# A change to a kernel

A Trainium2 kernel in Tile for eight cores. Each change is traced through the code before it is run; then its result is given, and at the end why.

## The inputs

From the reference program:

~~~python
kernel_name = 'mk_sandwich_d1_jaxref_r8_333c8b'
~~~

The reference program's inputs, by name, type and shape, before any split over the cores:

~~~text
L0_attn_hidden_states: bfloat16 [2, 1024, 512]
L0_attn_Wq: bfloat16 [512, 4096]
L0_attn_Wk: bfloat16 [512, 1024]
L0_attn_Wv: bfloat16 [512, 1024]
L0_attn_Wo: bfloat16 [4096, 512]
L0_ffn_w1: bfloat16 [1376, 512]
L0_ffn_w2: bfloat16 [1376, 512]
L0_ffn_w3: bfloat16 [512, 1376]
~~~

## The kernel

This version passes the check below. Lines that stand in the diff are not repeated here, as marked.

~~~python
import math
import numpy as np
import ml_dtypes
from concourse import mybir, bass
from concourse.kernels.custom_comms.mesh import tile_mesh_allgather_device, tile_mesh_alltoall_device
F32 = mybir.dt.float32
BF = mybir.dt.bfloat16
FP16 = mybir.dt.float16
I16 = mybir.dt.int16
AF = mybir.ActivationFunctionType
OP = mybir.AluOpType
AX = mybir.AxisListType
GROUPS = [list(range(8))]
NT = 1024
CODE = [-1.0, -0.6961928009986877, -0.5250730514526367, -0.39491748809814453, -0.28444138169288635,
        -0.18477343022823334, -0.09105003625154495, 0.0, 0.07958029955625534, 0.16093020141124725,
        0.24611230194568634, 0.33791524171829224, 0.44070982933044434, 0.5626170039176941,
        0.7229568362236023, 1.0]
SCALE = 1.0 / math.sqrt(128.0)
EPS = 1e-5
def input_shard_spec():
    g = ("core_b", "hbm")
    all8 = ("core_a", "core_b", "hbm")
    return {
        "L0_attn_Wq": (None, g),
        "L0_attn_Wk": (None, g),
        "L0_attn_Wv": (None, g),
        "L0_attn_Wo": (g, None),
        "L0_ffn_w1": (all8, None),
        "L0_ffn_w2": (all8, None),
        "L0_ffn_w3": (all8, None),
    }
def _tables():
    bf = ml_dtypes.bfloat16
    half = np.arange(64, dtype=np.float32)
    inv = 1.0 / 10000.0 ** (2.0 * half / 128)
    fr = np.arange(NT, dtype=np.float32)[None, :] * np.concatenate([inv, inv])[:, None]
    cos = np.cos(fr)
    sin = np.sin(fr)
    sin[64:] *= -1.0
    cs = np.stack([cos, sin], axis=1).reshape(128, 2, 2, 512).transpose(0, 2, 1, 3).reshape(128, 2048)
    p = np.arange(128)[:, None]
    a = np.arange(64)[None, :]
# ... lines 44 to 62 stand in the diff
        v = t[:].bitcast(dt)[0:shape[0], 0:m]
        if len(shape) == 3:
            v = v.rearrange("p (a b) -> p a b", a=shape[1])
# ... lines 66 to 71 stand in the diff
    with (
        nc.allow_low_precision("bf16 operands"),
        tc.sbuf_pool(name="const", bufs=1) as cp,
        tc.sbuf_pool(name="big", bufs=1) as big,
        tc.sbuf_pool(name="w2", bufs=2) as w2,
        tc.sbuf_pool(name="w3", bufs=3) as w3,
        tc.psum_pool(name="ps", bufs=1) as ps,
    ):
        nc.scalar.preload_act_table_set("natural_log_exp_and_others")
        k.cp, k.big, k.w2, k.w3, k.ps = cp, big, w2, w3, ps
        setup(tc, k, ins, outs)
        run(tc, k, False)
        flag = nc.values_load(k.bad[0:1, 0:1], min_val=0, max_val=128)
        with tc.If(flag > 0):
            load_x(nc, k)
            run(tc, k, True)
def setup(tc, k, ins, outs):
    nc = tc.nc
    cp, big = k.cp, k.big
    k.out = outs[0][:, :, :]
    k.x = ins["L0_attn_hidden_states"][:, :, :]
    small, cs, bias = _tables()
    t_small = nc.inline_tensor(small, name="tabsmall")
    t_cs = nc.inline_tensor(cs, name="tabcs")
    k.t_bias = nc.inline_tensor(bias, name="tabbias")
    tab = cp.tile([128, 512], BF, name="tab")
    k.wkv = cp.tile([128, 4, 512], BF, name="wkv")
    k.wq = cp.tile([128, 4, 1024], BF, name="wq")
# ... lines 100 to 106 stand in the diff
    xv = k.x.rearrange("b (c p) d -> b c p d", p=128)
    wq = ins["L0_attn_Wq"][:, :].rearrange("(k p) n -> p k n", p=128)
    k.xsrc = xv[bass.ds(b, 1)]
    def ldx(c, n=1):
        nc.sync.dma_start(out=k.x0[c // 4][:, c % 4:c % 4 + n, :],
                          in_=xv[bass.ds(b, 1), c:c + n, :, :].rearrange("o c p d -> p (o c) d"))
    nc.scalar.dma_start(out=tab[:], in_=t_small[:, :])
    ldx(0)
    ldx(1)
    ldx(2, 2)
    nc.scalar.dma_start(out=k.wkv[:, :, 256:512], in_=ins["L0_attn_Wv"][:, :].rearrange("(k p) n -> p k n", p=128))
    nc.scalar.dma_start(out=k.wkv[:, :, 0:256], in_=ins["L0_attn_Wk"][:, :].rearrange("(k p) n -> p k n", p=128))
    tv = t_cs[:, :].rearrange("p (h t f) -> p h t f", h=2, t=2)
    nc.sync.dma_start(out=k.tcs[0][:], in_=tv[:, 0])
    nc.sync.dma_start(out=k.wq[:, :, 0:512], in_=wq[:, :, 0:512])
    ldx(4, 4)
    nc.sync.dma_start(out=k.wq[:, :, 512:1024], in_=wq[:, :, 512:1024])
# ... lines 124 to 149 stand in the diff
NFN = 88064
def nf4_load(tc, k, ins):
    nc = tc.nc
    q = k.n([128, NFW], BF)
    nc.gpsimd.memset(q[:, 2048:NFW], 0.0)
    f1 = ins["L0_ffn_w1"][:, :].flatten()
    f2 = ins["L0_ffn_w2"][:, :].flatten()
    f3 = ins["L0_ffn_w3"][:, :].flatten()
    nc.sync.dma_start(out=q[0:43, 0:2048], in_=f1.rearrange("(p f) -> p f", f=2048))
    nc.sync.dma_start(out=q[43:86, 0:2048], in_=f2.rearrange("(p f) -> p f", f=2048))
    nc.sync.dma_start(out=q[86:128, 0:2048], in_=f3[0:42 * 2048].rearrange("(p f) -> p f", f=2048))
    nc.sync.dma_start(out=q[0:32, 2048:NFW], in_=f3[42 * 2048:NFN].rearrange("(p f) -> p f", f=64))
    return q
def nf4_steps(tc, k):
    nc = tc.nc
    big, w2 = k.big, k.w2
    W, N, NB = NFW, NFN, 33
    q = k.nq
    q3 = q.rearrange("p (b s) -> p b s", s=64)
    am = big.tile([128, NB], F32, name="nfam")
    nc.vector.tensor_reduce(out=am[:], in_=q3, axis=AX.X, op=OP.max, apply_absolute_value=True)
    yield
    rec = big.tile([128, NB], F32, name="nfrec")
    nc.vector.scalar_tensor_tensor(out=rec[:], in0=am[:], scalar=0.0, in1=am[:], op0=OP.is_equal, op1=OP.add)
    nc.vector.reciprocal(rec[:], rec[:])
    nc.vector.tensor_scalar(rec[:], rec[:], 32000.0, None, OP.mult)
    n16 = k.n([128, W], I16)
    nc.vector.tensor_tensor(out=n16.rearrange("p (b s) -> p b s", s=64), in0=q3,
                            in1=rec[:].unsqueeze(2).to_broadcast([128, NB, 64]), op=OP.mult)
    yield
    c16 = [float(np.float16(c)) for c in CODE]
    acc = k.n([128, W], FP16)
    first = True
    for i in range(1, 16):
        bound = float((np.float32(CODE[i - 1]) + np.float32(CODE[i])) * np.float32(0.5)) * 32000.0
        if i >= 8:
            op, d = OP.is_gt, c16[i] - c16[i - 1]
        else:
            op, d = OP.is_le, c16[i - 1] - c16[i]
        if first:
            nc.vector.tensor_scalar(acc, n16, bound, d, op, OP.mult)
            first = False
        else:
            t = k.n([128, W], FP16)
            nc.vector.tensor_scalar(t, n16, bound, d, op, OP.mult)
            nc.vector.tensor_tensor(out=acc, in0=acc, in1=t, op=OP.add)
        yield
    dq = q
    nc.vector.tensor_tensor(out=dq.rearrange("p (b s) -> p b s", s=64),
                            in0=acc.rearrange("p (b s) -> p b s", s=64),
                            in1=am[:].unsqueeze(2).to_broadcast([128, NB, 64]), op=OP.mult)
    scr = nc.dram_tensor("nfscr", [3 * N], BF)[:]
    nc.sync.dma_start(out=scr[0:128 * 2048].rearrange("(p f) -> p f", f=2048), in_=dq[:, 0:2048])
    nc.sync.dma_start(out=scr[128 * 2048:3 * N].rearrange("(p f) -> p f", f=64), in_=dq[0:32, 2048:W])
    w12 = k.n([86, 4, 512], BF)
    w3n = k.n([64, 1376], BF)
    nc.sync.dma_start(out=w12, in_=scr[0:2 * N].rearrange("(t p f) -> p t f", p=86, f=512))
    nc.sync.dma_start(out=w3n, in_=scr[2 * N:3 * N].rearrange("(p f) -> p f", f=1376))
    k.w12, k.w3n = w12, w3n
    yield
def nf4_gather(tc, k):
    nc = tc.nc
    big = k.big
# ... lines 213 to 224 stand in the diff
    m3 = mine[:, 1376:2080].rearrange("p (j d) -> p j d", d=64)
    nc.scalar.activation(m3[:, 0:10, :], pt[:, 0:10, :], AF.Copy)
    nc.scalar.activation(m3[0:96, 10, :], pt[0:96, 10, :], AF.Copy)
    nc.vector.memset(m3[96:128, 10, :], 0.0)
# ... lines 229 to 251 stand in the diff
def load_x(nc, k):
    k.x0 = [k.w2.tile([128, 4, 512], BF, name="x4", bufs=2) for _ in range(2)]
    for hf in range(2):
        nc.sync.dma_start(out=k.x0[hf][:], in_=k.xsrc[:, hf * 4:hf * 4 + 4].rearrange("o c p d -> p (o c) d"))
class Run:
    def __init__(self, tc, k, safe):
        self.tc, self.k, self.nc, self.safe = tc, k, tc.nc, safe
        nc = self.nc
        def bt(shape, dt, name):
            return k.big.tile(shape, dt, name=name)
        self.kr = bt([128, 2, NT + 64], BF, "kr")
# ... lines 263 to 285 stand in the diff
    def norm(self, hf):
        k, nc = self.k, self.nc
        xnT = k.w2.tile([128, 4, 512], BF, name="xnT", bufs=2)
        self.xnT[hf] = xnT
        V, Vs = self.V, self.Vs
# ... lines 291 to 305 stand in the diff
            nc.scalar.activation(V[:, c, :], pv[:, 0:256], AF.Copy)
# ... lines 307 to 374 stand in the diff
            nc.vector.tensor_tensor(out=m2[64:128, :], in0=kb[0:64, :], in1=sn[0:64, :], op=OP.mult)
            krs = kr[:, kv, 64 + t0:64 + t0 + 512]
# ... lines 377 to 404 stand in the diff
        xnT = self.xnT[hf]
        qc = k.w2.tile([128, 4, 512], BF, name="qc")
        qs = k.w2.tile([128, 4, 512], BF, name="qs")
# ... lines 408 to 432 stand in the diff
        qc, qs, qt = self.q[hf, kv]
        if kv == 0 and cl == 0:
# ... lines 435 to 505 stand in the diff
    tile_mesh_allgather_device(tc, every[:], mine[:], "R P F -> S P R F", replica_groups=GROUPS)
    bad = k.w3.tile([1, 1], F32, name="fbad")
    nc.vector.tensor_reduce(out=bad[:], in_=every[:].rearrange("p r f -> p (r f)"), axis=AX.X, op=OP.max)
    k.bad = k.w3.tile([1, 1], mybir.dt.int32, name="fint")
    nc.vector.tensor_copy(k.bad[:], bad[:])
# ... lines 511 to 609 stand in the diff
~~~

## The check

Each version is built for the chip and then run in the instruction-level simulator with its race detector on. The run must end, and the outputs must be finite and agree with the reference within bounds. A version can fail by a data race, a semaphore race, a deadlock, NaN or inf, wrong values, a read of memory that it has not written, or a refusal by the build. The simulator fills memory that was never written with NaN and refuses most reads of bytes that still belong to an earlier tile. Tile gives a tile its slot at its first write; tiles of one tag take their slots in the order in which the code first writes them, while other ready work may be reordered; a deadlock over slots is found when the kernel is built.

## Change 1, to the kernel above

~~~diff
--- before.py
+++ after.py
@@ -44,19 +44,15 @@
     band = ((p >= a) & (p <= a + 64)).astype(np.float32)
     mk = np.concatenate([band, band], axis=1)
     mk0 = np.concatenate([band * (p >= 64), band], axis=1)
-    causal = np.concatenate([p <= a, p <= a + 64], axis=1).astype(np.float32)
+    causal = (p <= np.arange(128)[None, :]).astype(np.float32)
     small = np.concatenate([np.eye(128, dtype=np.float32), mk, mk0, causal], axis=1)
-    def wide(m):
-        return np.repeat(m.reshape(128, 2, 1, 64), 4, axis=2).reshape(128, 512)
-    bias = np.concatenate([(1.0 - wide(mk)) * -1e30, (1.0 - wide(mk0)) * -1e30], axis=1)
+    bias = np.concatenate([np.tile((1.0 - mk) * -1e30, (1, 4)), np.tile((1.0 - mk0) * -1e30, (1, 4))], axis=1)
     return small.astype(bf), cs.astype(bf), bias.astype(bf)
 class K:
-    def b(self):
-        return self.w2.tile([128, 512], BF, name="b", bufs=16)
-    def f(self):
-        return self.w2.tile([128, 512], F32, name="f", bufs=6)
+    def t(self, tag, bufs, dt=BF, n=512):
+        return self.w2.tile([128, n], dt, name=tag, bufs=bufs)
     def n(self, shape, dt):
-        t = self.w2.tile([128, 2112], BF, name="n4", bufs=5)
+        t = self.w2.tile([128, 2112], BF, name="n4", bufs=4)
         m = 1
         for v in shape[1:]:
             m *= v
@@ -66,6 +62,9 @@
         elif len(shape) == 4:
             v = v.rearrange("p (a b c) -> p a b c", a=shape[1], b=shape[2])
         return v
+    def tr(self):
+        return self.ps.tile([128, 1024], BF, name="tr", bufs=2)
+PIECES = [(0, 4), (4, 2), (6, 2)]
 def kernel(tc, ins, outs):
     nc = tc.nc
     k = K()
@@ -100,7 +99,7 @@
     k.wo = cp.tile([128, 8, 512], BF, name="wo")
     k.tcs = [cp.tile([128, 2, 512], BF, name="tcs%d" % i) for i in range(2)]
     k.x0 = [k.w2.tile([128, 4, 512], BF, name="x4", bufs=2) for _ in range(2)]
-    k.xr = cp.tile([128, 2, 512], BF, name="xr")
+    k.xr = cp.tile([128, len(PIECES), 512], BF, name="xr")
     pid = nc.sync.partition_id()
     b = nc.sync.snap(nc.s_assert_within(pid >> 2, 0, 1))
     ro = nc.sync.snap(pid * 16)
@@ -124,26 +123,23 @@
     k.nq = nf4_load(tc, k, ins)
     nc.sync.dma_start(out=k.tcs[1][:], in_=tv[:, 1])
     nc.sync.dma_start(out=k.wo[:], in_=ins["L0_attn_Wo"][:, :].rearrange("(h p) n -> p h n", p=128))
-    for hf in range(2):
+    for i, (c0, n) in enumerate(PIECES):
         for bb in range(2):
-            for c in range(4):
-                p0 = bb * 64 + c * 16
-                nc.sync.dma_start(out=k.xr[p0:p0 + 16, hf, :], in_=xv[bb, hf * 4 + c, bass.ds(ro, 16), :])
+            for c in range(n):
+                p0 = (bb * n + c) * 16
+                nc.sync.dma_start(out=k.xr[p0:p0 + 16, i, :], in_=xv[bb, c0 + c, bass.ds(ro, 16), :])
     k.cos = [t[:, 0, :] for t in k.tcs]
     k.sin = [t[:, 1, :] for t in k.tcs]
     k.id = tab[:, 0:128]
     def wide(i):
-        t = tab[:, i * 128:(i + 1) * 128].rearrange("p (b a) -> p b a", b=2)
-        return t.unsqueeze(2).to_broadcast([128, 2, 4, 64])
+        return tab[:, i * 128:(i + 1) * 128].unsqueeze(1).to_broadcast([128, 4, 128])
     k.mk, k.mk0, k.causal = wide(1), wide(2), wide(3)
     k.reset = cp.tile([128, 512], BF, name="reset")
     nc.gpsimd.memset(k.reset[:], 1.0)
     nc.gpsimd.memset(k.reset[:].rearrange("p (c t) -> p c t", t=128)[:, :, 0:1], 0.0)
     k.reset = k.reset[:]
-    k.tiny = cp.tile([128, 1], F32, name="tiny")
-    nc.vector.memset(k.tiny[:], 2.0 ** -63)
-    k.ones2 = cp.tile([128, 128], BF, name="ones2")
-    k.ones1 = cp.tile([128, 128], BF, name="ones1")
+    k.ones2 = cp.tile([128, 1], BF, name="ones2")
+    k.ones1 = cp.tile([128, 1], BF, name="ones1")
     nc.vector.memset(k.ones2[:], 2.0)
     nc.vector.memset(k.ones1[:], 1.0)
 NFW = 2112
@@ -213,12 +209,12 @@
     w12, w3n = k.w12, k.w3n
     mine = k.n([128, 2080], BF)
     for w in range(2):
-        pt = k.ps.tile([128, 4, 2, 86], BF, name="tr", bufs=1)
+        pt = k.tr()[:, 0:688].rearrange("p (a b c) -> p a b c", a=4, b=2)
         for dk in range(4):
             for r in range(2):
                 nc.tensor.transpose(pt[:, dk, r, :], w12[:, w * 2 + r, dk * 128:(dk + 1) * 128], k.id[0:86, 0:86])
-        nc.scalar.activation(mine[:, w * 688:(w + 1) * 688], pt[:].rearrange("p a b c -> p (a b c)"), AF.Copy)
-    pt = k.ps.tile([128, 11, 64], BF, name="tr", bufs=1)
+        nc.scalar.activation(mine[:, w * 688:(w + 1) * 688], pt.rearrange("p a b c -> p (a b c)"), AF.Copy)
+    pt = k.tr()[:, 0:704].rearrange("p (a b) -> p a b", a=11)
     for j in range(11):
         m = 128 if j < 10 else 96
         nc.tensor.transpose(pt[0:m, j, :], w3n[:, j * 128:j * 128 + m], k.id[0:64, 0:64])
@@ -229,23 +225,26 @@
     k.dq = big.tile([128, 8, 2080], BF, name="dqall")
     tile_mesh_allgather_device(tc, k.dq[:], mine, "R P F -> S P R F", replica_groups=GROUPS)
 def ln_stats(nc, k, src, name):
-    st = k.w3.tile([128, 6], F32, name=name + "st")
-    mv = k.w3.tile([128, 2], F32, name=name + "mv")
-    rs = k.w3.tile([128, 1], F32, name=name + "rs")
-    nc.vector.bn_stats(out=st[:], in_=src)
-    nc.vector.bn_aggr(out=mv[:], in_=st[:])
-    nc.vector.tensor_scalar(rs[:], mv[:, 1:2], EPS, None, OP.add)
-    nc.scalar.activation(rs[:], rs[:], AF.Ln)
-    nc.scalar.activation(rs[:], rs[:], AF.Exp, scale=-0.5)
+    P = src.shape[0]
+    st = k.w3.tile([128, 6], F32, name=name + "st")[0:P]
+    mv = k.w3.tile([128, 2], F32, name=name + "mv")[0:P]
+    rs = k.w3.tile([128, 1], F32, name=name + "rs")[0:P]
+    nc.vector.bn_stats(out=st, in_=src)
+    nc.vector.bn_aggr(out=mv, in_=st)
+    nc.vector.tensor_scalar(rs, mv[:, 1:2], EPS, None, OP.add)
+    nc.scalar.activation(rs, rs, AF.Ln)
+    nc.scalar.activation(rs, rs, AF.Exp, scale=-0.5)
     return mv, rs
 def psum(k, tag, bufs):
     return k.ps.tile([128, 512], F32, name=tag, bufs=bufs)
+def tr4(k):
+    return k.tr()[:, 0:512].rearrange("p (a b) -> p a b", a=4)
 def sub_max(nc, k, acc, sb):
-    pt = k.ps.tile([128, 4, 128], BF, name="tr", bufs=1)
+    pt = tr4(k)
     for i in range(4):
         nc.tensor.transpose(pt[:, i, :], sb[:, i * 128:(i + 1) * 128], k.id)
     nm = k.w3.tile([128, 4], BF, name="nm")
-    nc.vector.tensor_reduce(out=nm[:], in_=pt[:], axis=AX.X, op=OP.max, negate=True)
+    nc.vector.tensor_reduce(out=nm[:], in_=pt, axis=AX.X, op=OP.max, negate=True)
     for i in range(4):
         nc.tensor.matmul(acc[:, i * 128:(i + 1) * 128], nm[:, i:i + 1].to_broadcast([128, 128]), k.id,
                          start=False, stop=(i == 3), skip_group_check=True)
@@ -263,23 +262,21 @@
         self.krp = bt([128, 2, NT + 64], BF, "krp")
         self.kt = bt([128, 2, NT], BF, "kt")
         self.ktT = bt([128, 2, 8, 128], BF, "ktT")
-        self.E = bt([128, 2, NT], BF, "E")
+        self.E = {}
         self.V = bt([128, 8, 256], BF, "V")
         self.Vs = bt([128, 8, 256], BF, "Vs")
-        self.R = {}
         self.gk = bt([128, 2, 8, 2], F32, "gk")
         self.av = bt([128, 2, 8], F32, "av")
+        self.rk = bt([128, 2, 8], F32, "rk")
+        self.rq = bt([128, 2, 2, 4, 4], F32, "rq")
+        self.rs = bt([128, 8, 2, 4], F32, "rs")
+        self.R = {}
         self.xnT = [None, None]
+        self.q = {}
+        self.oT = {}
         if safe:
             k.nb = k.n([128, 1024], BF)
             nc.sync.dma_start(out=k.nb, in_=k.t_bias[:, :])
-        self.q = {}
-        self.oT = {}
-        self.fe = bt([128, 40], F32, "fe")
-        self.fr = bt([128, 40], F32, "fr")
-        self.nf = 0
-        nc.vector.memset(self.fe[:], 0.0)
-        nc.vector.memset(self.fr[:], 0.0)
         nc.gpsimd.memset(self.kr[:, :, 0:64], 0.0)
         nc.gpsimd.memset(self.krp[:, :, 0:64], 0.0)
         nc.gpsimd.memset(self.Vs[0:64, 0, :], 0.0)
@@ -291,15 +288,15 @@
         for cl in range(4):
             c = hf * 4 + cl
             mv, rs = ln_stats(nc, k, k.x0[hf][:, cl, :], "a")
-            xn = k.b()
-            nc.vector.tensor_scalar(xn[:], k.x0[hf][:, cl, :], mv[:, 0:1], rs[:], OP.subtract, OP.mult)
-            pt = k.ps.tile([128, 4, 128], BF, name="tr", bufs=1)
+            xn = k.t("xn", 2)
+            nc.vector.tensor_scalar(xn[:], k.x0[hf][:, cl, :], mv[:, 0:1], rs, OP.subtract, OP.mult)
+            pt = tr4(k)
             for dk in range(4):
                 nc.tensor.transpose(pt[:, dk, :], xn[:, dk * 128:(dk + 1) * 128], k.id)
-            nc.scalar.activation(xnT[:, :, cl * 128:(cl + 1) * 128], pt[:], AF.Copy)
+            nc.scalar.activation(xnT[:, :, cl * 128:(cl + 1) * 128], pt, AF.Copy)
         for cl in range(4):
             c = hf * 4 + cl
-            pv = psum(k, "pk", 1)
+            pv = psum(k, "pj", 2)
             for dk in range(4):
                 nc.tensor.matmul(pv[:, 0:256], xnT[:, dk, cl * 128:(cl + 1) * 128], k.wkv[:, dk, 256:512],
                                  start=(dk == 0), stop=(dk == 3))
@@ -307,68 +304,53 @@
             nc.vector.tensor_copy(Vs[64:128, c, :], V[0:64, c, :])
             if c < 7:
                 nc.vector.tensor_copy(Vs[0:64, c + 1, :], V[64:128, c, :])
-    def flag(self):
-        i = self.nf
-        self.nf += 1
-        return self.fe[:, i:i + 1], self.fr[:, i:i + 1]
-    def exp(self, out, in_, acc, scale=1.0):
-        if self.safe:
-            self.nc.scalar.activation(out, in_, AF.Exp, scale=scale)
-        else:
-            self.nc.scalar.activation(out, in_, AF.Exp, scale=scale, accum_out=acc)
-    def recip(self, pz, acc):
-        k, nc = self.k, self.nc
-        lz = k.f()
-        nc.scalar.activation(lz[:], pz[:], AF.Ln, bias=k.tiny[:])
-        rz = k.b()
-        if self.safe:
-            nc.scalar.activation(rz[:], lz[:], AF.Exp, scale=-1.0)
-        else:
-            nc.scalar.activation(rz[:], lz[:], AF.Exp, scale=-1.0, accum_out=acc)
-        return rz
     def keys(self, hf):
         k, nc = self.k, self.nc
         t0 = hf * 512
-        xnT, kr, krp, kt, E = self.xnT[hf], self.kr, self.krp, self.kt, self.E
+        xnT, kr, krp, kt = self.xnT[hf], self.kr, self.krp, self.kt
+        E = self.E[hf] = k.big.tile([128, 2, 512], BF, name="E")
         for kv in range(2):
-            fe, fr = self.flag()
-            pk = psum(k, "pk", 1)
+            pk = psum(k, "pj", 2)
             for dk in range(4):
                 nc.tensor.matmul(pk[:], k.wkv[:, dk, kv * 128:(kv + 1) * 128], xnT[:, dk, :],
                                  start=(dk == 0), stop=(dk == 3))
-            kb = k.b()
+            kb = k.t("kb", 2)
             nc.scalar.activation(kb[:], pk[:], AF.Copy)
             if self.safe:
                 sub_max(nc, k, pk, kb)
-            ek = k.b()
-            self.exp(ek[:], pk[:], fe)
-            ab = k.b()
+            ek = k.t("ek", 2)
+            nc.scalar.activation(ek[:], pk[:], AF.Exp)
+            ab = k.t("kx", 2)
             nc.scalar.activation(ab[:], kb[:], AF.Abs)
-            eb = k.f()
+            eb = k.t("f", 4, F32)
             nc.scalar.activation(eb[:], ab[:], AF.Exp, scale=-1.0)
             nc.scalar.activation(eb[:], eb[:], AF.Ln, bias=1.0)
             nc.vector.scalar_tensor_tensor(out=eb[:], in0=kb[:], scalar=0.0, in1=eb[:], op0=OP.min, op1=OP.subtract)
-            Gs = k.f()[:]
+            Gs = k.t("f", 4, F32)[:]
             nc.vector.tensor_tensor_scan(out=Gs, data0=k.reset, data1=eb[:], initial=0.0, op0=OP.mult, op1=OP.add)
             G3 = Gs.rearrange("p (c t) -> p c t", t=128)
             nc.vector.tensor_copy(self.gk[:, kv, hf * 4:hf * 4 + 4, :], G3[:, :, 63:128:64])
-            Gc = k.f()
+            Gc = k.t("f", 4, F32)
             nc.vector.tensor_tensor(out=Gc[:].rearrange("p (c t) -> p c t", t=128), in0=G3,
                                     in1=G3[:, :, 63:64].to_broadcast([128, 4, 128]), op=OP.subtract)
-            nc.scalar.activation(E[:, kv, t0:t0 + 512], Gc[:], AF.Exp, scale=1.0 / 16)
-            pz = psum(k, "z", 1)
-            nc.tensor.matmul(pz[:], k.ones1[:], ek[:], start=True, stop=True)
-            lz = k.f()
-            nc.scalar.activation(lz[:], pz[:], AF.Ln, bias=k.tiny[:])
-            if not self.safe:
-                jk = k.b()
-                nc.scalar.activation(jk[:], lz[:], AF.Exp, scale=-1.0, accum_out=fr)
-            nc.vector.scalar_tensor_tensor(out=lz[:], in0=Gc[:], scalar=1.0 / 16, in1=lz[:], op0=OP.mult, op1=OP.add)
-            wk = k.b()
-            nc.scalar.activation(wk[:], lz[:], AF.Exp, scale=-1.0)
+            nc.scalar.activation(E[:, kv, :], Gc[:], AF.Exp, scale=1.0 / 16)
+            wk = k.t("kx", 2)
+            nc.scalar.activation(wk[:], Gc[:], AF.Exp, scale=-1.0 / 16)
             nc.vector.tensor_tensor(out=kt[:, kv, t0:t0 + 512], in0=ek[:], in1=wk[:], op=OP.mult)
-            m1 = k.b()
-            m2 = k.b()
+            pt = k.tr()
+            zz = pt[:].bitcast(F32)[:, 256:512]
+            for i in range(4):
+                nc.tensor.matmul(zz[:, i:i + 1], ek[:, i * 128:(i + 1) * 128], k.ones1[:, 0:1], start=True, stop=True,
+                                 skip_group_check=True)
+            nc.vector.reciprocal(self.rk[:, kv, hf * 4:hf * 4 + 4], zz[:, 0:4])
+            p4 = pt[:, 0:512].rearrange("p (a b) -> p a b", a=4)
+            for i in range(4):
+                nc.tensor.transpose(p4[:, i, :], kt[:, kv, t0 + i * 128:t0 + (i + 1) * 128], k.id)
+            nc.vector.tensor_tensor(out=self.ktT[:, kv, hf * 4:hf * 4 + 4, :], in0=p4,
+                                    in1=self.rk[:, kv, hf * 4:hf * 4 + 4].unsqueeze(2).to_broadcast([128, 4, 128]),
+                                    op=OP.mult)
+            m1 = k.t("kx", 2)
+            m2 = k.t("kx", 2)
             sn = k.sin[hf]
             nc.vector.tensor_tensor(out=m1[:], in0=kb[:], in1=k.cos[hf], op=OP.mult)
             nc.vector.tensor_tensor(out=m2[0:64, :], in0=kb[64:128, :], in1=sn[64:128, :], op=OP.mult)
@@ -377,28 +359,22 @@
             nc.vector.tensor_tensor(out=krs, in0=m1[:], in1=m2[:], op=OP.add)
             nc.vector.tensor_copy(krp[0:64, kv, 64 + t0:64 + t0 + 512], krs[64:128, :])
             nc.vector.tensor_copy(krp[64:128, kv, 64 + t0:64 + t0 + 512], krs[0:64, :])
-            pt = k.ps.tile([128, 4, 128], BF, name="tr", bufs=1)
-            for i in range(4):
-                nc.tensor.transpose(pt[:, i, :], kt[:, kv, t0 + i * 128:t0 + (i + 1) * 128], k.id)
-            nc.scalar.activation(self.ktT[:, kv, hf * 4:hf * 4 + 4, :], pt[:], AF.Copy)
-    def states(self, hf):
+    def state(self, kv, c):
         k, nc = self.k, self.nc
         gk, av, R, V = self.gk, self.av, self.R, self.V
-        for c in range(hf * 4, hf * 4 + 4):
-            if c == 0:
-                continue
-            for kv in range(2):
-                d = k.w3.tile([128, 1], F32, name="dd")
-                nc.vector.tensor_tensor(out=d[:], in0=gk[:, kv, c - 1, 1:2], in1=gk[:, kv, c - 1, 0:1], op=OP.subtract)
-                nc.vector.tensor_tensor(out=d[:], in0=d[:], in1=gk[:, kv, c, 0:1], op=OP.add)
-                nc.scalar.activation(av[:, kv, c:c + 1], d[:], AF.Exp, scale=1.0 / 16)
-                pu = psum(k, "pk", 1)
-                nc.tensor.matmul(pu[:, 0:128], self.ktT[:, kv, c - 1, :], V[:, c - 1, kv * 128:(kv + 1) * 128],
-                                 start=True, stop=(c == 1))
-                if c > 1:
-                    nc.tensor.matmul(pu[:, 0:128], k.id, R[kv, c - 1][:], start=False, stop=True)
-                R[kv, c] = k.w3.tile([128, 128], BF, name="R", bufs=9)
-                nc.scalar.activation(R[kv, c][:], pu[:, 0:128], AF.Copy, scale=av[:, kv, c:c + 1])
+        if c == 0:
+            return
+        d = k.w3.tile([128, 1], F32, name="dd")
+        nc.vector.tensor_tensor(out=d[:], in0=gk[:, kv, c - 1, 1:2], in1=gk[:, kv, c - 1, 0:1], op=OP.subtract)
+        nc.vector.tensor_tensor(out=d[:], in0=d[:], in1=gk[:, kv, c, 0:1], op=OP.add)
+        nc.scalar.activation(av[:, kv, c:c + 1], d[:], AF.Exp, scale=1.0 / 16)
+        pu = psum(k, "pj", 2)
+        nc.tensor.matmul(pu[:, 0:128], self.ktT[:, kv, c - 1, :], V[:, c - 1, kv * 128:(kv + 1) * 128],
+                         start=True, stop=(c == 1))
+        if c > 1:
+            nc.tensor.matmul(pu[:, 0:128], k.id, R[kv, c - 1][:], start=False, stop=True)
+        R[kv, c] = k.w3.tile([128, 128], BF, name="R", bufs=6)
+        nc.scalar.activation(R[kv, c][:], pu[:, 0:128], AF.Copy, scale=av[:, kv, c:c + 1])
     def queries(self, hf, kv):
         k, nc = self.k, self.nc
         t0 = hf * 512
@@ -408,25 +384,24 @@
         qt = k.w2.tile([128, 4, 512], BF, name="qt")
         self.q[hf, kv] = qc, qs, qt
         for h in range(4):
-            fe, fr = self.flag()
-            pq = psum(k, "pq", 2)
+            pq = psum(k, "pj", 2)
             ch = (kv * 4 + h) * 128
             for dk in range(4):
                 nc.tensor.matmul(pq[:], k.wq[:, dk, ch:ch + 128], xnT[:, dk, :], start=(dk == 0), stop=(dk == 3))
-            qb = k.b()
+            qb = k.t("qb", 2)
             nc.scalar.activation(qb[:], pq[:], AF.Copy)
             if self.safe:
                 sub_max(nc, k, pq, qb)
-            eq = k.b()
-            self.exp(eq[:], pq[:], fe)
+            eq = k.t("eq", 2)
+            nc.scalar.activation(eq[:], pq[:], AF.Exp)
             nc.vector.tensor_tensor(out=qc[:, h, :], in0=qb[:], in1=k.cos[hf], op=OP.mult)
             nc.gpsimd.tensor_tensor(out=qs[:, h, :], in0=qb[:], in1=k.sin[hf], op=OP.mult)
-            pz = psum(k, "z", 1)
-            nc.tensor.matmul(pz[:], k.ones2[:], eq[:], start=True, stop=True)
-            rz = self.recip(pz, fr)
-            e2 = k.b()
-            nc.gpsimd.tensor_tensor(out=e2[:], in0=eq[:], in1=self.E[:, kv, t0:t0 + 512], op=OP.mult)
-            nc.vector.tensor_tensor(out=qt[:, h, :], in0=e2[:], in1=rz[:], op=OP.mult)
+            nc.gpsimd.tensor_tensor(out=qt[:, h, :], in0=eq[:], in1=self.E[hf][:, kv, :], op=OP.mult)
+            zz = k.tr()[:].bitcast(F32)
+            for i in range(4):
+                nc.tensor.matmul(zz[:, i:i + 1], eq[:, i * 128:(i + 1) * 128], k.ones2[:, 0:1], start=True, stop=True,
+                                 skip_group_check=True)
+            nc.vector.reciprocal(self.rq[:, hf, kv, h, :], zz[:, 0:4])
     def attend(self, hf, kv, cl):
         k, nc, safe = self.k, self.nc, self.safe
         kr, krp, kt, V, Vs, R = self.kr, self.krp, self.kt, self.V, self.Vs, self.R
@@ -435,71 +410,95 @@
             self.oT[hf] = k.w2.tile([128, 8, 512], BF, name="oT", bufs=1)
         oT = self.oT[hf]
         c = hf * 4 + cl
-        fe, fr = self.flag()
+        ck = slice(cl * 128, (cl + 1) * 128)
+        vv = slice(kv * 128, (kv + 1) * 128)
+        def h4(t):
+            return t.rearrange("p (h q) -> p h q", h=4)
         psS = psum(k, "s", 1)
         if safe:
             nc.tensor.matmul(psS[:], k.id, k.nb[:, 512:1024] if c == 0 else k.nb[:, 0:512],
                              start=True, stop=False, skip_group_check=True)
         for bl in range(2):
             w0 = c * 128 + bl * 64
-            o = psS[:, bl * 256:(bl + 1) * 256]
-            rc = qc[:, :, cl * 128 + bl * 64:cl * 128 + bl * 64 + 64]
-            rs_ = qs[:, :, cl * 128 + bl * 64:cl * 128 + bl * 64 + 64]
-            nc.tensor.matmul(o, kr[:, kv, w0:w0 + 128], rc, start=(not safe), stop=False, skip_group_check=True)
-            nc.tensor.matmul(o, krp[:, kv, w0:w0 + 128], rs_, start=False, stop=True, skip_group_check=True)
+            q0 = cl * 128 + bl * 64
+            o = h4(psS[:])[:, :, bl * 64:bl * 64 + 64]
+            nc.tensor.matmul(o, kr[:, kv, w0:w0 + 128], qc[:, :, q0:q0 + 64],
+                             start=(not safe), stop=False, skip_group_check=True)
+            nc.tensor.matmul(o, krp[:, kv, w0:w0 + 128], qs[:, :, q0:q0 + 64],
+                             start=False, stop=True, skip_group_check=True)
         if safe:
-            sb = k.b()
+            sb = k.t("p", 2)
             nc.scalar.activation(sb[:], psS[:], AF.Copy)
             sub_max(nc, k, psS, sb)
-        p = k.b()
-        self.exp(p[:], psS[:], fe, SCALE)
-        pm = k.b()
-        def w4(t):
-            return t.rearrange("p (b h a) -> p b h a", b=2, h=4)
-        nc.gpsimd.tensor_tensor(out=w4(pm[:]), in0=w4(p[:]), in1=k.mk0 if c == 0 else k.mk, op=OP.mult)
-        pz = psum(k, "z", 1)
-        nc.tensor.matmul(pz[:], k.ones2[:], pm[:], start=True, stop=True)
-        rz = self.recip(pz, fr)
-        pn = k.b()
-        nc.vector.tensor_tensor(out=pn[:], in0=pm[:], in1=rz[:], op=OP.mult)
-        qv = qt[:, :, cl * 128:(cl + 1) * 128].rearrange("p h (b a) -> p b h a", b=2)
-        pA = psum(k, "ao", 2)
-        nc.tensor.matmul(pA[:], kt[:, kv, c * 128:(c + 1) * 128], qv, start=True, stop=True)
-        am = k.b()
-        last = nc.vector.tensor_tensor(out=w4(am[:]), in0=w4(pA[:]), in1=k.causal, op=OP.mult)
-        pO = psum(k, "ao", 2)
-        vv = slice(kv * 128, (kv + 1) * 128)
-        nc.tensor.matmul(pO[:], V[:, c, vv], am[:], start=True, stop=False, skip_group_check=True)
-        if c > 0:
-            nc.tensor.matmul(pO[:], R[kv, c][:], qv, start=False, stop=False, skip_group_check=True)
-        nc.tensor.matmul(pO[:, 0:256], Vs[:, c, vv], pn[:, 0:256], start=False, stop=False, skip_group_check=True)
-        nc.tensor.matmul(pO[:, 256:512], V[:, c, vv], pn[:, 256:512], start=False, stop=True, skip_group_check=True)
-        ov = oT[:, kv * 4:kv * 4 + 4, cl * 128:(cl + 1) * 128].rearrange("p h (b a) -> p b h a", b=2)
-        nc.scalar.activation(ov, w4(pO[:]), AF.Copy)
+        p = k.t("p", 2)
+        nc.scalar.activation(p[:], psS[:], AF.Exp, scale=SCALE)
+        pA = psum(k, "a", 1)
+        nc.tensor.matmul(pA[:], kt[:, kv, c * 128:(c + 1) * 128], qt[:, :, ck], start=True, stop=True)
+        am = k.t("am", 2)
+        nc.vector.scalar_tensor_tensor(out=h4(am[:]), in0=h4(pA[:]), scalar=self.rk[:, kv, c:c + 1], in1=k.causal,
+                                       op0=OP.mult, op1=OP.mult)
+        pm = k.t("pm", 2)
+        nc.gpsimd.tensor_tensor(out=h4(pm[:]), in0=h4(p[:]), in1=k.mk0 if c == 0 else k.mk, op=OP.mult)
+        pg = psum(k, "og", 1)
+        for h in range(4):
+            hs = slice(h * 128, (h + 1) * 128)
+            nc.tensor.matmul(pg[:, hs], am[:, hs], V[:, c, vv], start=True, stop=(c == 0), skip_group_check=True)
+            if c > 0:
+                nc.tensor.matmul(pg[:, hs], qt[:, h, ck], R[kv, c][:], start=False, stop=True, skip_group_check=True)
+        t2 = k.t("t2", 2)
+        for h in range(4):
+            hs = slice(h * 128, (h + 1) * 128)
+            nc.scalar.activation(t2[:, hs], pg[:, hs], AF.Copy, scale=self.rq[:, hf, kv, h, cl:cl + 1])
+        pt = k.tr()
+        zz = pt[:].bitcast(F32)[:, 256:512]
+        for h in range(4):
+            hs = slice(h * 128, (h + 1) * 128)
+            nc.tensor.matmul(zz[:, h:h + 1], pm[:, hs], k.ones2[:, 0:1], start=True, stop=True, skip_group_check=True)
+        po = psum(k, "os", 1)
+        for h in range(4):
+            hs = slice(h * 128, (h + 1) * 128)
+            nc.tensor.matmul(po[0:64, hs], pm[:, h * 128:h * 128 + 64], Vs[:, c, vv], start=True, stop=True,
+                             skip_group_check=True)
+            nc.tensor.matmul(po[64:128, hs], pm[:, h * 128 + 64:h * 128 + 128], V[:, c, vv], start=True, stop=True,
+                             skip_group_check=True)
+        nc.vector.reciprocal(self.rs[:, c, kv, :], zz[:, 0:4])
+        ob = k.t("ob", 2)
+        for h in range(4):
+            hs = slice(h * 128, (h + 1) * 128)
+            last = nc.vector.scalar_tensor_tensor(out=ob[:, hs], in0=po[:, hs], scalar=self.rs[:, c, kv, h:h + 1],
+                                                  in1=t2[:, hs], op0=OP.mult, op1=OP.add)
+        for h in range(4):
+            hs = slice(h * 128, (h + 1) * 128)
+            nc.tensor.transpose(pt[:, hs], ob[:, hs], k.id)
+        nc.scalar.activation(oT[:, kv * 4:kv * 4 + 4, ck], h4(pt[:, 0:512]), AF.Copy)
         return last
-    def project(self, hf):
+    def project(self, hf, cl, part, slot):
         k, nc = self.k, self.nc
-        oT = self.oT[hf]
-        part = k.w2.tile([128, 4, 512], BF, name="x4", bufs=2)
-        for cl in range(4):
-            pw = psum(k, "pk", 1)
-            for h in range(8):
-                nc.tensor.matmul(pw[:], oT[:, h, cl * 128:(cl + 1) * 128], k.wo[:, h, :], start=(h == 0), stop=(h == 7))
-            nc.scalar.activation(part[:, cl, :], pw[:], AF.Copy)
-        recv = k.w2.tile([128, 8, 512], BF, name="rx", bufs=2)[0:64]
-        tile_mesh_alltoall_device(self.tc, recv, part[:], "R (S a) c f -> S (c a) R f", replica_groups=GROUPS)
+        pw = psum(k, "pj", 2)
+        for h in range(8):
+            nc.tensor.matmul(pw[:], self.oT[hf][:, h, cl * 128:(cl + 1) * 128], k.wo[:, h, :], start=(h == 0), stop=(h == 7))
+        nc.scalar.activation(part[:, slot, :], pw[:], AF.Copy)
+    def exchange(self, part, n):
+        k = self.k
+        recv = k.w2.tile([128, 8, 512], BF, name="rx", bufs=2)[0:n * 16]
+        tile_mesh_alltoall_device(self.tc, recv, part, "R (S a) c f -> S (c a) R f", replica_groups=GROUPS)
         return recv
 def raise_flags(tc, k, r):
     nc = tc.nc
-    m = k.w3.tile([128, 4], F32, name="fm")
-    nc.vector.tensor_reduce(out=m[:, 0:1], in_=r.fe[:], axis=AX.X, op=OP.max)
-    nc.vector.tensor_reduce(out=m[:, 1:2], in_=r.fr[:], axis=AX.X, op=OP.max)
-    nc.vector.tensor_scalar(m[:, 2:3], m[:, 0:1], 2.0 ** 50, None, OP.is_gt)
-    nc.vector.tensor_scalar(m[:, 3:4], m[:, 1:2], 2.0 ** 40, None, OP.is_gt)
+    m = k.t("f", 4, F32)[:, 0:144]
+    nc.vector.tensor_copy(m[:, 0:16], r.rk[:].rearrange("p a b -> p (a b)"))
+    nc.vector.tensor_copy(m[:, 16:80], r.rq[:].rearrange("p a b c d -> p (a b c d)"))
+    nc.vector.tensor_copy(m[:, 80:144], r.rs[:].rearrange("p a b c -> p (a b c)"))
+    g = k.t("f", 4, F32)[:, 0:144]
+    nc.vector.tensor_scalar(g, m, 2.0 ** -50, None, OP.is_ge)
+    nc.vector.tensor_scalar(m, m, 2.0 ** 50, None, OP.is_le)
+    nc.vector.tensor_tensor(out=g, in0=g, in1=m, op=OP.mult)
+    ok = k.w3.tile([128, 1], F32, name="fok")
+    nc.vector.tensor_reduce(out=ok[:], in_=g, axis=AX.X, op=OP.min)
     fb = k.w3.tile([128, 1], BF, name="fb")
-    nc.vector.tensor_tensor(out=fb[:], in0=m[:, 2:3], in1=m[:, 3:4], op=OP.max)
-    pt = psum(k, "z", 1)
-    nc.tensor.matmul(pt[:, 0:1], k.ones1[:], fb[:], start=True, stop=True)
+    nc.vector.tensor_scalar(fb[:], ok[:], 0.5, None, OP.is_lt)
+    pt = k.tr()[:].bitcast(F32)
+    nc.tensor.matmul(pt[0:1, 0:1], k.ones1[:], fb[:], start=True, stop=True)
     mine = k.w3.tile([1, 16], BF, name="fmine")
     nc.vector.tensor_copy(mine[:], pt[0:1, 0:1].to_broadcast([1, 16]))
     every = k.w3.tile([1, 8, 16], BF, name="fevery")
@@ -511,99 +510,124 @@
 def run(tc, k, safe):
     r = Run(tc, k, safe)
     steps = nf4_steps(tc, k) if not safe else iter(())
-    def attend(hf, kv, n):
-        for cl in range(4):
-            last = r.attend(hf, kv, cl)
-            if not safe:
-                with tc.issue_after(last.ins):
-                    for _ in range(n):
-                        next(steps, None)
+    def attend(hf, kv, cl, n):
+        if cl < 3:
+            r.state(kv, hf * 4 + cl + 1)
+        last = r.attend(hf, kv, cl)
+        if not safe:
+            with tc.issue_after(last.ins):
+                for _ in range(n):
+                    next(steps, None)
+    def part():
+        return k.w2.tile([128, 4, 512], BF, name="x4", bufs=2)
     r.norm(0)
     r.keys(0)
     r.queries(0, 0)
-    r.states(0)
-    attend(0, 0, 1)
+    for cl in range(4):
+        attend(0, 0, cl, 2)
+    r.queries(0, 1)
     r.norm(1)
     r.keys(1)
-    r.queries(0, 1)
-    attend(0, 1, 1)
-    recv0 = r.project(0)
+    for cl in range(4):
+        attend(0, 1, cl, 2)
+    pt = part()
+    for cl in range(4):
+        r.project(0, cl, pt, cl)
+    recv0 = r.exchange(pt[:], 4)
+    r.state(0, 4)
+    r.state(1, 4)
     r.queries(1, 0)
-    r.states(1)
-    attend(1, 0, 2)
     r.queries(1, 1)
-    attend(1, 1, 1)
+    attend(1, 0, 0, 4)
+    attend(1, 1, 0, 1)
     if not safe:
         nf4_gather(tc, k)
+    pt = part()
+    r.project(1, 0, pt, 0)
+    attend(1, 0, 1, 0)
+    attend(1, 1, 1, 0)
+    r.project(1, 1, pt, 1)
+    recv1 = r.exchange(pt[:, 0:2], 2)
+    attend(1, 0, 2, 0)
+    attend(1, 1, 2, 0)
+    r.project(1, 2, pt, 2)
+    ffn(tc, k, 0, recv0)
+    attend(1, 0, 3, 0)
+    attend(1, 1, 3, 0)
+    if not safe:
         raise_flags(tc, k, r)
-    recv1 = r.project(1)
-    ffn(tc, k, 0, recv0)
+    r.project(1, 3, pt, 3)
+    recv2 = r.exchange(pt[:, 2:4], 2)
     ffn(tc, k, 1, recv1)
-def ffn(tc, k, hf, recv):
+    ffn(tc, k, 2, recv2)
+def ffn(tc, k, piece, recv):
     nc = tc.nc
-    w2, w3 = k.w2, k.w3
+    w2 = k.w2
+    c0, n = PIECES[piece]
+    hp = n * 16
+    P = 2 * hp
     rv = recv.rearrange("p (b t u) f -> p b t u f", b=2, t=2)
-    r1 = k.n([64, 2, 2, 512], BF)
+    r1 = k.n([hp, 2, 2, 512], BF)
     for b in range(2):
         nc.vector.tensor_tensor(out=r1[:, b], in0=rv[:, b, 0], in1=rv[:, b, 1], op=OP.add)
-    at = k.f()
+    at = k.t("f", 4, F32)[0:P]
     for b in range(2):
-        nc.vector.tensor_tensor(out=at[b * 64:(b + 1) * 64, :], in0=r1[:, b, 0], in1=r1[:, b, 1], op=OP.add)
-    mv, rs = ln_stats(nc, k, at[:], "b")
-    y1 = k.f()
-    nc.vector.tensor_scalar(at[:], at[:], mv[:, 0:1], rs[:], OP.subtract, OP.mult)
-    nc.vector.tensor_tensor(out=y1[:], in0=at[:], in1=k.xr[:, hf, :], op=OP.add)
-    mv, rs = ln_stats(nc, k, y1[:], "c")
-    xn = k.b()
-    nc.vector.tensor_scalar(xn[:], y1[:], mv[:, 0:1], rs[:], OP.subtract, OP.mult)
-    pt = k.ps.tile([128, 4, 128], BF, name="tr", bufs=1)
+        nc.vector.tensor_tensor(out=at[b * hp:(b + 1) * hp, :], in0=r1[:, b, 0], in1=r1[:, b, 1], op=OP.add)
+    mv, rs = ln_stats(nc, k, at, "b")
+    y1 = k.t("y1", 2, F32)[0:P]
+    nc.vector.tensor_scalar(at, at, mv[:, 0:1], rs, OP.subtract, OP.mult)
+    nc.vector.tensor_tensor(out=y1, in0=at, in1=k.xr[0:P, piece, :], op=OP.add)
+    mv, rs = ln_stats(nc, k, y1, "c")
+    xn = k.t("xn", 2)[0:P]
+    nc.vector.tensor_scalar(xn, y1, mv[:, 0:1], rs, OP.subtract, OP.mult)
+    pt = tr4(k)
     for dk in range(4):
-        nc.tensor.transpose(pt[:, dk, :], xn[:, dk * 128:(dk + 1) * 128], k.id)
-    xT = k.b()[:].rearrange("p (a b) -> p a b", a=4)
-    nc.scalar.activation(xT, pt[:], AF.Copy)
+        nc.tensor.transpose(pt[:, dk, 0:P], xn[:, dk * 128:(dk + 1) * 128], k.id[0:P, 0:P])
+    xT = k.t("kx", 2)[:].rearrange("p (a b) -> p a b", a=4)
+    nc.scalar.activation(xT[:, :, 0:P], pt[:, :, 0:P], AF.Copy)
     hh = k.n([128, 1376], BF)
     hT = k.n([128, 11, 128], BF)
     for i in range(4):
-        pg = psum(k, "pq", 2)
-        pu = psum(k, "s", 1)
+        pg = psum(k, "pj", 2)[0:P, 0:344]
+        pu = psum(k, "s", 1)[0:P, 0:344]
         for w, dst in ((0, pg), (1, pu)):
             for dk in range(4):
                 o = w * 688 + dk * 172
-                nc.tensor.matmul(dst[:, 0:344], xT[:, dk, :], k.dq[:, 2 * i:2 * i + 2, o:o + 172],
+                nc.tensor.matmul(dst, xT[:, dk, 0:P], k.dq[:, 2 * i:2 * i + 2, o:o + 172],
                                  start=(dk == 0), stop=(dk == 3))
-        sg = k.b()[:, 0:344]
-        nc.scalar.activation(sg, pg[:, 0:344], AF.Exp, scale=-1.0)
+        sg = k.t("kb", 2)[0:P, 0:344]
+        nc.scalar.activation(sg, pg, AF.Exp, scale=-1.0)
         nc.vector.tensor_scalar(sg, sg, 1e18, None, OP.min)
-        lg = k.f()[:, 0:344]
+        lg = k.t("f", 4, F32)[0:P, 0:344]
         nc.scalar.activation(lg, sg, AF.Ln, bias=1.0)
         nc.scalar.activation(sg, lg, AF.Exp, scale=-1.0)
-        nc.vector.tensor_tensor(out=lg, in0=sg, in1=pg[:, 0:344], op=OP.mult)
-        nc.vector.tensor_tensor(out=hh[:, i * 344:(i + 1) * 344], in0=lg, in1=pu[:, 0:344], op=OP.mult)
+        nc.vector.tensor_tensor(out=lg, in0=sg, in1=pg, op=OP.mult)
+        nc.vector.tensor_tensor(out=hh[0:P, i * 344:(i + 1) * 344], in0=lg, in1=pu, op=OP.mult)
     for j0 in (0, 4, 8):
-        n = min(4, 11 - j0)
-        pt = k.ps.tile([128, 4, 128], BF, name="tr", bufs=1)
-        for j in range(j0, j0 + n):
-            m = 128 if j < 10 else 96
-            nc.tensor.transpose(pt[0:m, j - j0, :], hh[:, j * 128:j * 128 + m], k.id)
+        m = min(4, 11 - j0)
+        pt = tr4(k)
+        for j in range(j0, j0 + m):
+            w = 128 if j < 10 else 96
+            nc.tensor.transpose(pt[0:w, j - j0, 0:P], hh[0:P, j * 128:j * 128 + w], k.id[0:P, 0:P])
         if j0 < 8:
-            nc.scalar.activation(hT[:, j0:j0 + n, :], pt[:, 0:n, :], AF.Copy)
+            nc.scalar.activation(hT[:, j0:j0 + m, 0:P], pt[:, 0:m, 0:P], AF.Copy)
         else:
-            nc.scalar.activation(hT[:, 8:10, :], pt[:, 0:2, :], AF.Copy)
-            nc.scalar.activation(hT[0:96, 10, :], pt[0:96, 2, :], AF.Copy)
-    pf = psum(k, "pq", 2)
+            nc.scalar.activation(hT[:, 8:10, 0:P], pt[:, 0:2, 0:P], AF.Copy)
+            nc.scalar.activation(hT[0:96, 10, 0:P], pt[0:96, 2, 0:P], AF.Copy)
+    pf = psum(k, "pj", 2)[0:P]
     w3v = k.dq[:, :, 1376:2080].rearrange("p r (j d) -> p r j d", d=64)
     for j in range(11):
         m = 128 if j < 10 else 96
-        nc.tensor.matmul(pf[:], hT[0:m, j, :], w3v[0:m, :, j, :], start=(j == 0), stop=(j == 10))
-    mv, rs = ln_stats(nc, k, pf[:], "d")
-    yo = k.f()
-    nc.vector.tensor_scalar(yo[:], pf[:], mv[:, 0:1], rs[:], OP.subtract, OP.mult)
-    yb = k.b()
-    nc.vector.tensor_tensor(out=yb[:], in0=yo[:], in1=y1[:], op=OP.add)
-    ev = w2.tile([128, 8, 512], BF, name="rx", bufs=2)
-    tile_mesh_allgather_device(tc, ev[:], yb[:], "R P F -> S P R F", replica_groups=GROUPS)
+        nc.tensor.matmul(pf, hT[0:m, j, 0:P], w3v[0:m, :, j, :], start=(j == 0), stop=(j == 10))
+    mv, rs = ln_stats(nc, k, pf, "d")
+    yo = k.t("f", 4, F32)[0:P]
+    nc.vector.tensor_scalar(yo, pf, mv[:, 0:1], rs, OP.subtract, OP.mult)
+    yb = k.t("ek", 2)[0:P]
+    nc.vector.tensor_tensor(out=yb, in0=yo, in1=y1, op=OP.add)
+    ev = w2.tile([128, 8, 512], BF, name="rx", bufs=2)[0:P]
+    tile_mesh_allgather_device(tc, ev, yb, "R P F -> S P R F", replica_groups=GROUPS)
     ovw = k.out.rearrange("b (c r a) d -> b c a r d", c=8, r=8)
     for b in range(2):
-        for c in range(4):
-            p0 = b * 64 + c * 16
-            nc.sync.dma_start(out=ovw[b, hf * 4 + c], in_=ev[p0:p0 + 16, :, :])
+        for c in range(n):
+            p0 = (b * n + c) * 16
+            nc.sync.dma_start(out=ovw[b, c0 + c], in_=ev[p0:p0 + 16, :, :])
~~~

### Trace

**Step 1, inventory in diff order.**
- Tables: `causal` is written as one 128x128 comparison, `bias` is tiled head-major.
- `K`: `b`/`f` give way to `t(tag, bufs)`; `n4` goes from 5 to 4 bufs; `tr()` has 2 bufs; `PIECES` is added.
- Setup: `xr` gets three pieces, `wide` broadcasts over 4 heads, `tiny` goes, `ones1`/`ones2` shrink to one column.
- `nf4_gather`, `ln_stats`, `sub_max`: views of `k.tr()`, slices `[0:P]`.
- `Run`: `E` is per half; `rk`, `rq`, `rs` are added; `fe`/`fr` are removed.
- `norm`, `keys`, `state`, `queries`, `attend`: new tags, sums in `zz`, output computed token-major and transposed back.
- `project`/`exchange`, `raise_flags`, `run`, `ffn`: three pieces, new order.

**Step 2, table shapes.** `small` is 128+128+128+128 = 512 columns, equal to `tab`. `wide(3)` reads columns 384:512. Column (h, q) of `psS` has q = bl*64+a, and `mk` is `[band, band]` over q. `np.tile(..., (1, 4))` gives 512 columns per mask, so `bias` is 1024 wide, as `k.nb` is. All agree.

**Step 3, PSUM.** Tags are `tr` 2, `pj` 2, `s` 1, `a` 1, `og` 1, `os` 1, each 2 KiB: 8 banks exactly. The old tags `pk`, `z`, `pq`, `ao` have no remaining use in the printed lines.

**Step 4, SBUF growth.** Old `b`+`f`+`n4` is 16384+12288+21120 = 49792 bytes. New: eleven BF tags by 2 KiB = 22528, `f` 8192, `y1` 4096, `n4` 16896, total 51712. Growth is 1920; `E` gives back 2048, `R` 768, the ones tiles about 500; `xr` costs 1024 and `rk`/`rq`/`rs` 576, while `fe`/`fr` return 320. The net is about zero.

**Step 5, does `n4` with 4 slots lock?** `q`, `n16`, `acc` hold three and every `t` uses the fourth in turn. After the loop `n16` and the last `t` are free, so `w12` and `w3n` fit; `mine` takes the slot of `acc` or `q`. In the safe run `nb` is held with `r1`, `hh`, `hT`: four. No cycle.

**Step 6, are the nf4 steps finished before the gather?** Yields: 1+1+15+1 = 18. Calls: 8 in half 0 kv 0, 8 in kv 1, then 4 in `attend(1, 0, 0, 4)`. The 18th falls there and sets `k.w12` before `nf4_gather`.

**Step 7, `E` with one slot in `big`.** `E[0]` is read by `queries(0, 0)` and `queries(0, 1)`. The run places `r.queries(0, 1)` before `r.keys(1)`, where `E[1]` is first written. Both readers precede the new tile, so it waits rather than locks.

**Step 8, other slots.** `kx`: `ab`, `wk`, `m1`, `m2` in turn, with at most two needed together. `f`: `eb`, `Gs`, `Gc` make three of four. `qc`/`qs`/`qt` default to 2: (1,0) and (1,1) come after all half-0 attends. `oT` has one slot: `project(0, 0..3)` precedes `attend(1, 0, 0)`. `R` with 6: at chunk 5 the live ones are R[0,4], R[1,4], R[0,5], R[1,5]. `x4`: `pt` follows `x0[0]`, the second follows `x0[1]`.

**Step 9, `rx` with 2.** Order of first writes: recv0, recv1, ev0, recv2, ev1, ev2. ev0 takes recv0's slot after `r1`, recv2 can take ev0's after the output DMAs, ev1 can then take recv1's, ev2 the next free one. No tile waits on a later one.

**Step 10, `zz` sharing a bank with transposes.** `zz` in `keys` is fp32 columns 256:512, bytes 1024..2047; `p4` is bytes 0..1023. Each `start=True` matmul clears the bank's bits, but the Trainium skill's PSUM page says bits are cleared and not data, and no column is accumulated further. The reciprocal on VectorE could meet a transpose in the same bank; both are views of one tile, and Tile serializes same-bank pairs of two engines within a tensor. That collision is closed.

**Step 11, accumulation in `pg`, `po`, `psS`.** For `pg`, h=0 opens and is finished by the `R` matmul before h=1 opens; h=3 likewise. `po[0:64]` and `po[64:128]` are separate quadrants, and the output start 64 is a legal column tile. `psS` bl=0 starts and adds, then bl=1 starts on other columns; bl=0 data stays. In safe mode the bias matmul opens all 512 columns and the rest add.

**Step 12, algebra.** `zz[:, i]` has tokens on partitions, so `rk[:, kv, c]` is the key scale: used in `ktT` by token and in `am` with keys on partitions. `qt` is unnormalised; `rq[:, hf, kv, h, cl:cl+1]` scales `pg` rows, which are queries. Both `am` and the state term get it. `rs` scales `po`. The factor 2 stays in `ones2` for both branches. Key windows: bl=0 uses `Vs`, bl=1 uses `V`, as before.

**Step 13, operand legality.** `scalar_tensor_tensor` has one PSUM input each (`pA`, `po`); the others are in SBUF. GpSimd reads `qb`, `sin`, `eq`, `E`, `p`, `mk` and `mk0`, all SBUF. Transposes are BF into BF.

**Step 14, `state` order.** `state(0, 4)` reads `gk` of chunks 3 and 4; `keys(1)` wrote chunk 4 earlier. Inside half 0 the greatest c is 3. For c=1 no `R` is read.

**Step 15, three pieces.** n=2: hp=32, P=64. The alltoall gives (c a) = 32 partitions, `recv[0:32]`. `at[32:64]` is written from inputs starting at 0, both inputs in one quadrant. `xr` rows (bb*2+c)*16 match, as do the output rows. The transposes use `k.id[0:64, 0:64]`, and `hT[0:m, j, 0:P]` is read only where it was copied. `pt[:, 0:2]` is sent while `pt[:, 2]` is written: disjoint bytes. How the collective treats a sliced source is not printed.

**Step 16, flags.** 16+64+64 = 144 columns, and `raise_flags` follows the last `attend`, so `rk`, `rq`, `rs` are fully written. `pt[0:1, 0:1]` comes from `ones1` [128,1] and `fb` [128,1]. For query 0, mask row p=64 is kept, so the sum is nonzero and no false flag arises.

**Step 17, weighing.** No fault was found. The riskiest new access is the `zz`/`p4` bank sharing in `keys`, closed by both being slices of `pt = k.tr()`. Remaining doubt lies in the collective's handling of sliced pieces and in bf16 rounding of unnormalised terms. The forecast is a pass.

Verdict before the run: it passes the check (chance of passing: 77 in 100).

### Result

The version passed the check.

## Why change 1 passed

A near version deadlocked:

~~~text
concourse.bass_interp.DeadlockException: Deadlock detected!
Tile R_1320 (needed by I-1321, InstActivation from kernel.py::379) is waiting for a slot of tag 'R' (without tag= or offset=, a tile's tag is its name) of pool 'w3' (bufs=6); all of that tag's slots are held by R_1266, R_1275, R_1284, R_1293, R_1302, R_1311.
Tile pj_1334 (needed by I-1335, InstMatmult from kernel.py::392) is waiting for a slot of tag 'pj' (without tag= or offset=, a tile's tag is its name) of pool 'ps' (bufs=2); all of that tag's slots are held by pj_1317, pj_1326.
If the tiles on a line above must be live at the same time, raise bufs= for their tag or give some of them another tag.
[cut]
~~~

From that version to this one (the hunks that bear on the fault; one other is left out):

~~~diff
--- before.py
+++ after.py
@@ -360,22 +360,20 @@
             nc.vector.tensor_copy(krp[0:64, kv, 64 + t0:64 + t0 + 512], krs[64:128, :])
             nc.vector.tensor_copy(krp[64:128, kv, 64 + t0:64 + t0 + 512], krs[0:64, :])
-    def states(self, hf):
+    def state(self, kv, c):
         k, nc = self.k, self.nc
         gk, av, R, V = self.gk, self.av, self.R, self.V
-        for c in range(hf * 4, hf * 4 + 4):
-            if c == 0:
-                continue
-            for kv in range(2):
-                d = k.w3.tile([128, 1], F32, name="dd")
-                nc.vector.tensor_tensor(out=d[:], in0=gk[:, kv, c - 1, 1:2], in1=gk[:, kv, c - 1, 0:1], op=OP.subtract)
-                nc.vector.tensor_tensor(out=d[:], in0=d[:], in1=gk[:, kv, c, 0:1], op=OP.add)
-                nc.scalar.activation(av[:, kv, c:c + 1], d[:], AF.Exp, scale=1.0 / 16)
-                pu = psum(k, "pj", 2)
-                nc.tensor.matmul(pu[:, 0:128], self.ktT[:, kv, c - 1, :], V[:, c - 1, kv * 128:(kv + 1) * 128],
-                                 start=True, stop=(c == 1))
-                if c > 1:
-                    nc.tensor.matmul(pu[:, 0:128], k.id, R[kv, c - 1][:], start=False, stop=True)
-                R[kv, c] = k.w3.tile([128, 128], BF, name="R", bufs=6)
-                nc.scalar.activation(R[kv, c][:], pu[:, 0:128], AF.Copy, scale=av[:, kv, c:c + 1])
+        if c == 0:
+            return
+        d = k.w3.tile([128, 1], F32, name="dd")
+        nc.vector.tensor_tensor(out=d[:], in0=gk[:, kv, c - 1, 1:2], in1=gk[:, kv, c - 1, 0:1], op=OP.subtract)
+        nc.vector.tensor_tensor(out=d[:], in0=d[:], in1=gk[:, kv, c, 0:1], op=OP.add)
+        nc.scalar.activation(av[:, kv, c:c + 1], d[:], AF.Exp, scale=1.0 / 16)
+        pu = psum(k, "pj", 2)
+        nc.tensor.matmul(pu[:, 0:128], self.ktT[:, kv, c - 1, :], V[:, c - 1, kv * 128:(kv + 1) * 128],
+                         start=True, stop=(c == 1))
+        if c > 1:
+            nc.tensor.matmul(pu[:, 0:128], k.id, R[kv, c - 1][:], start=False, stop=True)
+        R[kv, c] = k.w3.tile([128, 128], BF, name="R", bufs=6)
+        nc.scalar.activation(R[kv, c][:], pu[:, 0:128], AF.Copy, scale=av[:, kv, c:c + 1])
     def queries(self, hf, kv):
         k, nc = self.k, self.nc
@@ -514,4 +512,6 @@
     steps = nf4_steps(tc, k) if not safe else iter(())
     def attend(hf, kv, cl, n):
+        if cl < 3:
+            r.state(kv, hf * 4 + cl + 1)
         last = r.attend(hf, kv, cl)
         if not safe:
@@ -536,5 +535,6 @@
         r.project(0, cl, pt, cl)
     recv0 = r.exchange(pt[:], 4)
-    r.states(1)
+    r.state(0, 4)
+    r.state(1, 4)
     r.queries(1, 0)
     r.queries(1, 1)
~~~

The place where it could most easily have broken is the `R` tag, whose `bufs` fell from 9 to 6 in change 1. In the near version `r.states(1)` runs before `r.queries(1, 0)` and writes eight `R` tiles, chunks 4 to 7 for two kv. The six holders in the message, R_1266 to R_1311, are nine ids apart, which fits chunks 4 to 6. Counted from the hunk header, line 379 of the near version is the activation that writes `R[kv, c]`, and line 392 is the `pq` matmul in `queries`. R_1320 is the seventh tile of the call, `R[0, 7]`. Its `pu` is pj_1317, three ids before it, which cannot be freed until the blocked activation runs; pj_1326, nine ids later, is the `pu` of `R[1, 7]`. pj_1334 is the first `pq` of `r.queries(1, 0)`. The `R` readers in `r.attend` need those queries, so the cycle closes.

In the passing version, of the states for chunks 4 to 7, only `r.state(0, 4)` and `r.state(1, 4)` precede the half-1 queries. Each later state comes from `r.state(kv, hf * 4 + cl + 1)` directly before an attend. When `R[0, 5]` is first written, only `R[0, 4]` and `R[1, 4]` need to stay live, so no `pu` is stuck. The deciding rule comes from the code and the message: a tile waits for a slot of its tag, and the readers that free one must not themselves wait on it.

The trace in hindsight. The forecast was right. Step 8 decided it, by the live set at chunk 5: "R[0,4], R[1,4], R[0,5], R[1,5]", four tiles against six slots, a safe upper count. It did not tie `R` to the two `pj` slots that `pu` and `pq` share, which is the other half of the near version's cycle, and step 17 ranked the `zz`/`p4` bank sharing as the riskiest access instead. Steps 3, 4, 6 and 16 recount correctly: 8 banks, 51712 bytes, 18 yields, 144 columns. Step 15 rested on an unprinted collective for the sliced source; the pass settles that, and the rounding doubt of step 17, for the simulator only. On a chip: not run.

To carry over. When a change cuts the slots of a tag whose tiles carry state between loop steps, count the tiles written before their first freeing reader, and check whether their producers hold slots of another tag, such as PSUM, that this reader's own inputs need.
